# A change to a kernel

A Trainium2 kernel in Tile for eight cores. Each change is traced through the code before it is run; then its result is given, and at the end why.

## The inputs

From the reference program:

~~~python
kernel_name = 'mk_macaron_d2_jaxref_r8_bb349e'
~~~

The reference program's inputs, by name, type and shape, before any split over the cores:

~~~text
L0_attn_x: bfloat16 [16, 256, 128]
L0_attn_W_theta: bfloat16 [32, 128]
L0_attn_W_phi: bfloat16 [32, 128]
L0_attn_W_g: bfloat16 [128, 128]
L0_ffn_w1_w: bfloat16 [512, 128]
L0_ffn_w1_s: bfloat16 [512]
L0_ffn_w2_w: bfloat16 [512, 128]
L0_ffn_w2_s: bfloat16 [512]
L0_ffn_h1_w: bfloat16 [512, 512]
L0_ffn_h1_s: bfloat16 [512]
L0_ffn_h2_w: bfloat16 [512, 512]
L0_ffn_h2_s: bfloat16 [512]
L0_ffn_w3_w: bfloat16 [128, 512]
L0_ffn_w3_s: bfloat16 [128]
L1_attn_W_Q: bfloat16 [128, 128]
L1_attn_W_K: bfloat16 [128, 128]
L1_attn_W_V: bfloat16 [128, 128]
L1_attn_W_O: bfloat16 [128, 128]
L1_ffn_Wr: bfloat16 [8, 128]
L1_ffn_A: bfloat16 [8, 64, 128]
L1_ffn_Bw: bfloat16 [8, 128, 64]
~~~

## The kernel

This version passes the check below.

~~~python
import numpy as np
import ml_dtypes
from concourse import mybir
BF = mybir.dt.bfloat16
F32 = mybir.dt.float32
I32 = mybir.dt.int32
ACT = mybir.ActivationFunctionType
OP = mybir.AluOpType
AX = mybir.AxisListType
_SHARD = ("core_a", "core_b", "hbm")
SCALE = float(1.0 / np.sqrt(8.0))
SAFE = 75.0 * 75.0 * 8.0
def input_shard_spec():
    return {"L0_attn_x": (_SHARD, None, None)}
def _consts():
    p = np.arange(128)
    ident = np.eye(128)
    rot = np.zeros((128, 128))
    rot[p[1::2], p[0::2]] = -1.0
    rot[p[0::2], p[1::2]] = 1.0
    mneg = np.where(p[None, :] > p[:, None], -1e30, 0.0)
    blk = (p[None, :] // 8 == p[:, None] // 8).astype(np.float32)
    sel = np.repeat(p[:, None, None] % 32 == np.arange(4)[None, :, None], 128, axis=2).reshape(128, 512)
    b = np.concatenate([ident, rot, blk, np.zeros((128, 128)), mneg, sel], axis=1).astype(ml_dtypes.bfloat16)
    onehot = 0.25 * (p[:, None] // 16 == np.arange(8)[None, :])
    half = (p[:, None] // 8 % 4 == np.arange(4)[None, :])
    k = (p % 8) // 2
    inv = 10000.0 ** (-2.0 * k / 8.0)
    ang = np.arange(256)[None, :] * inv[:, None]
    f = np.concatenate([onehot, half, np.cos(ang), np.sin(ang)], axis=1).astype(np.float32)
    return b, f
def kernel(tc, ins, outs):
    nc = tc.nc
    out = outs[0]
    cb_np, cf_np = _consts()
    cb_d = nc.inline_tensor(cb_np, name="cbf")
    cf_d = nc.inline_tensor(cf_np, name="cff")
    with (
        tc.sbuf_pool(name="wp", bufs=1) as wp,
        tc.sbuf_pool(name="ap", bufs=2) as sp,
        tc.psum_pool(name="rp", bufs=1) as rp,
        tc.psum_pool(name="pp", bufs=6) as pp,
    ):
        def psum(dt=F32):
            return pp.tile([128, 512 if dt == F32 else 1024], dt, name="ps", tag="ps")
        x_sb = wp.tile([128, 4, 128], BF, name="x_sb")
        idt = wp.tile([128, 128], BF, name="idt")
        cb = wp.tile([128, 1152], BF, name="cb")
        cf = wp.tile([128, 524], F32, name="cf")
        sc = wp.tile([128, 17], BF, name="sc")
        w1n = wp.tile([128, 4, 128], BF, name="w1n")
        w2n = wp.tile([128, 4, 128], BF, name="w2n")
        h1n = wp.tile([128, 4, 512], BF, name="h1n")
        h2n = wp.tile([128, 4, 512], BF, name="h2n")
        w3n = wp.tile([128, 512], BF, name="w3n")
        wth = wp.tile([128, 128], BF, name="wth")
        wph = wp.tile([128, 128], BF, name="wph")
        wgn = wp.tile([128, 128], BF, name="wgn")
        wqn = wp.tile([128, 4, 128], BF, name="wqn")
        ann = wp.tile([128, 4, 128], BF, name="ann")
        bwn = wp.tile([128, 8, 64], BF, name="bwn")
        wrn = wp.tile([128, 128], BF, name="wrn")
        nmT = [wp.tile([128, 256], BF, name=f"nmT{b}") for b in range(2)]
        vag = [wp.tile([128, 2, 16, 9], BF, name=f"vag{b}") for b in range(2)]
        ident = idt[:]
        rot, blk = cb[:, 128:256], cb[:, 256:384]
        mneg = cb[:, 384:640]
        sel = cb[:, 640:1152].rearrange("p (j s) -> p j s", j=4)
        onehot, m4 = cf[:, 0:8], cf[:, 8:12]
        cossin = cf[:, 12:524]
        neghalf = wp.tile([128, 2], F32, name="neghalf")
        rows4 = lambda a: a[:, :].rearrange("(p t) i -> p t i", t=4)
        scol = lambda n: ins[f"L0_ffn_{n}_s"][:].rearrange("(p t) -> p t", t=4)
        nc.sync.dma_start(out=x_sb[:].rearrange("p (b t) f -> p b t f", b=2),
                          in_=ins["L0_attn_x"][:, :, :].rearrange("b (p t) f -> p b t f", p=128))
        nc.scalar.dma_start(out=sc[:, 0:4], in_=scol("w1"))
        nc.sync.dma_start(out=w1n[:], in_=rows4(ins["L0_ffn_w1_w"]))
        nc.scalar.dma_start(out=sc[:, 4:8], in_=scol("w2"))
        nc.scalar.dma_start(out=w2n[:], in_=rows4(ins["L0_ffn_w2_w"]))
        nc.sync.dma_start(out=h1n[:], in_=rows4(ins["L0_ffn_h1_w"]))
        nc.scalar.dma_start(out=sc[:, 8:12], in_=scol("h1"))
        nc.scalar.dma_start(out=sc[:, 12:16], in_=scol("h2"))
        nc.sync.dma_start(out=h2n[:], in_=rows4(ins["L0_ffn_h2_w"]))
        nc.scalar.dma_start(out=sc[:, 16:17], in_=ins["L0_ffn_w3_s"][:].rearrange("(t p) -> p t", p=128))
        nc.sync.dma_start(out=w3n[:], in_=ins["L0_ffn_w3_w"][:, :])
        one = wp.tile([128, 128], BF, name="one")
        nc.gpsimd.memset(one[:], 1.0)
        nc.gpsimd.affine_select(out=idt[:], in_=one[:], pattern=[[1, 128]], compare_op=OP.is_equal,
                                fill=0.0, base=0, channel_multiplier=-1)
        nc.vector.memset(neghalf[:], -0.5)
        for t in (wth, wph, wrn):
            nc.gpsimd.memset(t[:], 0.0)
        def late_loads():
            nc.gpsimd.dma_start(out=wgn[:], in_=ins["L0_attn_W_g"][:, :])
            nc.gpsimd.dma_start(out=wph[0:32, :], in_=ins["L0_attn_W_phi"][:, :])
            nc.gpsimd.dma_start(out=wth[0:32, :], in_=ins["L0_attn_W_theta"][:, :])
            nc.sync.dma_start(out=cb[:], in_=cb_d[:, :])
            nc.sync.dma_start(out=ann[:], in_=ins["L1_ffn_A"][:, :, :].rearrange("e r h -> (e r) h").rearrange("(p t) h -> p t h", t=4))
            nc.sync.dma_start(out=bwn[:], in_=ins["L1_ffn_Bw"][:, :, :].rearrange("e h r -> h e r"))
            nc.gpsimd.dma_start(out=wrn[0:8, :], in_=ins["L1_ffn_Wr"][:, :])
            for i, n in enumerate("QKVO"):
                nc.sync.dma_start(out=wqn[:, i, :], in_=ins[f"L1_attn_W_{n}"][:, :])
            nc.sync.dma_start(out=cf[:], in_=cf_d[:, :])
            for b in range(2):
                nc.gpsimd.memset(nmT[b][:], 0.0)
                nc.gpsimd.memset(vag[b][:, :, :, 8:9], 1.0)
        resid = [rp.tile([128, 512], F32, name=f"resid{b}") for b in range(2)]
        def load_resid(b):
            for t in range(2):
                nc.tensor.matmul(resid[b][:, 128 * t:128 * t + 128], lhsT=ident, rhs=x_sb[:, 2 * b + t, :],
                                 start=(t == 0), stop=False, skip_group_check=True)
        def accum(b, t, lhsT, rhs):
            nc.tensor.matmul(resid[b][:, 128 * t:128 * t + 128], lhsT=lhsT, rhs=rhs,
                             start=False, stop=False, skip_group_check=True)
        def layernorm(b, src=None, natural=False):
            st = sp.tile([128, 2, 6], F32, name="st")
            mv = sp.tile([128, 2, 2], F32, name="mv")
            rs = sp.tile([128, 2], F32, name="rs")
            ve = sp.tile([128, 2], F32, name="ve")
            xc = sp.tile([128, 2, 128], F32, name="xc")
            xt = sp.tile([128, 2, 128], BF, name="xt")
            xn = sp.tile([128, 256], BF, name="xn", bufs=4)
            if src is None:
                src = [resid[b][:, 128 * t:128 * t + 128] for t in range(2)]
            for t in range(2):
                nc.vector.bn_stats(st[:, t, :], src[t])
            for t in range(2):
                nc.vector.bn_aggr(mv[:, t, :], st[:, t, :])
            nc.vector.tensor_scalar(ve[:], mv[:, :, 1], 1e-5, None, OP.add)
            nc.gpsimd.tensor_tensor(rs[:], ve[:], neghalf[:], OP.pow)
            for t in range(2):
                nc.vector.tensor_scalar(xc[:, t, :], src[t], mv[:, t, 0:1], None, OP.subtract)
            for t in range(2):
                nc.vector.tensor_scalar(xt[:, t, :], xc[:, t, :], rs[:, t:t + 1], None, OP.mult)
            ps = psum(BF)
            for t in range(2):
                nc.tensor.transpose(ps[:, 128 * t:128 * t + 128], xt[:, t, :], ident)
            if natural:
                nc.vector.tensor_copy(xn[:].rearrange("f (p t) -> f t p", t=2), ps[:, 0:256].rearrange("f (t p) -> f t p", t=2))
            else:
                nc.vector.tensor_copy(xn[:], ps[:, 0:256])
            return xn
        dg = wp.tile([128, 17, 128], BF, name="dg")
        wT = wp.tile([128, 8, 128], BF, name="wT")
        h1T = wp.tile([128, 4, 512], BF, name="h1T")
        h2T = wp.tile([128, 4, 512], BF, name="h2T")
        w3T = wp.tile([128, 4, 128], BF, name="w3T")
        wgT = wp.tile([128, 256], BF, name="wgT")
        wtT = wp.tile([128, 128], BF, name="wtT")
        bwT = wp.tile([128, 4, 128], BF, name="bwT")
        woT = wp.tile([128, 2, 128], BF, name="woT")
        wrT = wp.tile([128, 8], BF, name="wrT")
        wqT = wp.tile([128, 4, 128], BF, name="wqT")
        flat = lambda a: a.rearrange("p a b -> p (a b)")
        vcopy = nc.vector.tensor_copy
        scopy = nc.scalar.copy
        def diag(col, n):
            nc.vector.tensor_tensor(dg[:, col:col + n, :], idt[:].rearrange("p (o f) -> p o f", o=1).to_broadcast([128, n, 128]),
                                    sc[:, col:col + n].rearrange("p (n o) -> p n o", o=1).to_broadcast([128, n, 128]), OP.mult)
        def scaled_T(blocks, cols, dst, copy):
            ps = psum()
            for i, (blk_, c) in enumerate(zip(blocks, cols)):
                nc.tensor.matmul(ps[:, 128 * i:128 * i + 128], lhsT=blk_, rhs=dg[:, c, :], start=True, stop=True)
            copy(dst, ps[:, 0:128 * len(blocks)])
        shalf = lambda o, i: nc.scalar.mul(o, i, 0.5)
        def prep_w1():
            diag(0, 4)
            scaled_T([w1n[:, t, :] for t in range(4)], range(4), flat(wT[:, 0:4, :]), vcopy)
        def prep_w2():
            diag(4, 4)
            scaled_T([w2n[:, t, :] for t in range(4)], range(4, 8), flat(wT[:, 4:8, :]), shalf)
        def prep_h(nat, col, dst, copies):
            diag(col, 4)
            for k in range(4):
                scaled_T([nat[:, t, k::4] for t in range(4)], range(col, col + 4), dst[:, k, :], copies[k])
        def prep_w3():
            diag(16, 1)
            scaled_T([w3n[:, t::4] for t in range(4)], [16] * 4, flat(w3T[:]), shalf)
        def prep_a1():
            ps = psum(BF)
            for t, w in enumerate((wph, wgn, wth)):
                nc.tensor.transpose(ps[:, 128 * t:128 * t + 128], w[:], ident)
            nc.scalar.copy(wgT[:], ps[:, 0:256])
            nc.scalar.copy(wtT[:], ps[:, 256:384])
        def prep_l1():
            ps = psum(BF)
            bf = bwn[:].rearrange("p e r -> p (e r)")
            for t in range(4):
                nc.tensor.transpose(ps[:, 128 * t:128 * t + 128], bf[:, t::4], ident)
            for t, w in enumerate((wqn[:, 2, :], wqn[:, 3, :], wrn[:])):
                nc.tensor.transpose(ps[:, 512 + 128 * t:640 + 128 * t], w, ident)
            nc.scalar.copy(flat(bwT[:]), ps[:, 0:512])
            nc.scalar.copy(flat(woT[:]), ps[:, 512:768])
            nc.scalar.copy(wrT[:], ps[:, 768:776])
            pq = psum()
            for i in range(2):
                nc.tensor.matmul(pq[:, 256 * i:256 * i + 128], lhsT=wqn[:, i, :], rhs=ident, start=True, stop=True)
                nc.tensor.matmul(pq[:, 256 * i + 128:256 * i + 256], lhsT=wqn[:, i, :], rhs=rot, start=True, stop=True)
            nc.scalar.copy(flat(wqT[:]), pq[:])
        def ffn(xn, b):
            g = sp.tile([128, 4, 256], BF, name="g")
            for hf in range(2):
                pa, pb = psum(), psum()
                for i in range(2):
                    nc.tensor.matmul(pa[:, 256 * i:256 * i + 256], lhsT=wT[:, 2 * hf + i, :], rhs=xn[:], start=True, stop=True)
                for i in range(2):
                    nc.tensor.matmul(pb[:, 256 * i:256 * i + 256], lhsT=wT[:, 4 + 2 * hf + i, :], rhs=xn[:], start=True, stop=True)
                th = sp.tile([128, 512], F32, name="th", bufs=4)
                nc.scalar.activation(th[:], pa[:], ACT.Tanh, scale=0.5)
                nc.vector.scalar_tensor_tensor(th[:], th[:], 1.0, pa[:], OP.add, OP.mult)
                nc.vector.tensor_tensor(flat(g[:, 2 * hf:2 * hf + 2, :]), th[:], pb[:], OP.mult)
            def layer(src, wt, name):
                dst = sp.tile([128, 4, 256], BF, name=name)
                ps = [psum(), psum()]
                for kp in range(2):
                    for hf in range(2):
                        for kt in (2 * kp, 2 * kp + 1):
                            for i in range(2):
                                m = 2 * hf + i
                                nc.tensor.matmul(ps[hf][:, 256 * i:256 * i + 256], lhsT=wt[:, kt, 128 * m:128 * m + 128],
                                                 rhs=src[:, kt, :], start=(kt == 0 and i == 0), stop=(kt == 3), skip_group_check=True)
                        if kp == 1:
                            nc.scalar.activation(flat(dst[:, 2 * hf:2 * hf + 2, :]), ps[hf][:], ACT.Gelu)
                return dst
            a1 = layer(g, h1T, "a1")
            a2 = layer(a1, h2T, "a2")
            for kp in range(2):
                for t in range(2):
                    for kt in (2 * kp, 2 * kp + 1):
                        accum(b, t, a2[:, kt, 128 * t:128 * t + 128], w3T[:, kt, :])
        def attn1(xn, b):
            ps = psum()
            for t in range(2):
                nc.tensor.matmul(ps[:, 256 * t:256 * t + 256], lhsT=xn[:, 128 * t:128 * t + 128], rhs=wgT[:], start=True, stop=True)
            pg = sp.tile([128, 2, 256], BF, name="pg")
            nc.vector.tensor_copy(pg[:, 0, :], ps[:, 0:256])
            nc.scalar.copy(pg[:, 1, :], ps[:, 256:512])
            ps2 = psum()
            nc.tensor.matmul(ps2[:, 0:256], lhsT=wtT[:], rhs=xn[:], start=True, stop=True)
            tht = sp.tile([128, 256], BF, name="tht")
            nc.scalar.copy(tht[:], ps2[:, 0:256])
            ps3 = psum()
            for t in range(2):
                nc.tensor.matmul(ps3[:, 0:128], lhsT=pg[:, t, 0:128], rhs=pg[:, t, 128:256], start=(t == 0), stop=(t == 1))
            mm = sp.tile([128, 128], BF, name="mm")
            nc.vector.tensor_scalar(mm[:], ps3[:, 0:128], float(1.0 / np.sqrt(128.0)), None, OP.mult)
            for t in range(2):
                accum(b, t, tht[:, 128 * t:128 * t + 128], mm[:])
        def moe(xn, b):
            ps = psum()
            lg = ps[:, 0:8]
            nc.tensor.matmul(lg, lhsT=xn[:, 0:1].to_broadcast([128, 128]), rhs=wrT[:], start=True, stop=True)
            mx = sp.tile([128, 8], F32, name="mx")
            nc.vector.max(mx[:], lg)
            nm = sp.tile([128, 1], F32, name="nm")
            nc.vector.tensor_scalar(nm[:], mx[:, 0:1], mx[:, 1:2], -0.5, OP.add, OP.mult)
            tg = sp.tile([128, 8], F32, name="tg")
            nc.scalar.activation(tg[:], lg, ACT.Tanh, bias=nm[:])
            gm = sp.tile([128, 8], F32, name="gm")
            nc.vector.scalar_tensor_tensor(gm[:], lg, mx[:, 1:2], onehot, OP.is_ge, OP.mult)
            gs = sp.tile([128, 8], F32, name="gs")
            gate = sp.tile([128, 1], F32, name="gate")
            nc.vector.scalar_tensor_tensor(gs[:], tg[:], 1.0, gm[:], OP.add, OP.mult, accum_out=gate[:])
            bg = sp.tile([128, 4, 128], BF, name="bg")
            nc.vector.tensor_scalar(flat(bg[:]), flat(bwT[:]), gate[:], None, OP.mult)
            ps = psum()
            for t in range(4):
                nc.tensor.matmul(ps[:, 0:128], lhsT=ann[:, t, :], rhs=bg[:, t, :], start=(t == 0), stop=(t == 3))
            wm = sp.tile([128, 128], BF, name="wm")
            nc.vector.scalar_tensor_tensor(wm[:], ident, 0.5, ps[:, 0:128], OP.mult, OP.add)
            for t in range(2):
                accum(b, t, xn[:, 128 * t:128 * t + 128], wm[:])
        qk = [wp.tile([128, 2, 256], BF, name=f"qk{b}") for b in range(2)]
        km = [wp.tile([128, 4, 256], BF, name=f"km{b}") for b in range(2)]
        def qkv(xn, b):
            sq = sp.tile([128, 2, 256], BF, name="sqk")
            for i in range(2):
                ps = psum()
                for r in range(2):
                    nc.tensor.matmul(ps[:, 256 * r:256 * r + 256], lhsT=wqT[:, 2 * i + r, :], rhs=xn[:], start=True, stop=True)
                nc.scalar.square(sq[:, i, :], ps[:, 0:256])
                tmp = sp.tile([128, 512], F32, name="ropet")
                nc.vector.tensor_tensor(tmp[:], ps[:], cossin, OP.mult)
                nc.vector.tensor_tensor(qk[b][:, i, :], tmp[:, 0:256], tmp[:, 256:512], OP.add)
            pn = psum()
            nc.tensor.matmul(pn[:], lhsT=blk, rhs=flat(sq[:]), start=True, stop=True)
            nrm = sp.tile([128, 2], F32, name="nrm")
            nc.vector.tensor_reduce(nrm[:], pn[:].rearrange("p (i s) -> p i s", i=2), AX.X, OP.max)
            prb = sp.tile([128, 1], BF, name="prb")
            nc.vector.tensor_tensor(prb[:], nrm[:, 0:1], nrm[:, 1:2], OP.mult)
            pt = psum(BF)
            nc.tensor.transpose(pt[0:1, 0:128], prb[:], ident)
            bound = sp.tile([1, 1], F32, name="bound")
            nc.vector.tensor_reduce(bound[:], pt[0:1, 0:128], AX.X, OP.max)
            safe = sp.tile([1, 1], I32, name="safe")
            nc.vector.tensor_scalar(safe[:], bound[:], SAFE, None, OP.is_le)
            for j in range(4):
                nc.vector.tensor_scalar(km[b][:, j, :], qk[b][:, 1, :], m4[:, j:j + 1], None, OP.mult)
            pv = psum()
            for t in range(2):
                nc.tensor.matmul(pv[:, 128 * t:128 * t + 128], lhsT=xn[:, 128 * t:128 * t + 128], rhs=woT[:, 0, :], start=True, stop=True)
            nc.scalar.copy(vag[b][:, :, :, 0:8], pv[:, 0:256].rearrange("p (t h d) -> p t h d", t=2, d=8))
            rv = nc.values_load(safe[:], min_val=0, max_val=1)
            with tc.If(rv == 0):
                true_max(b)
        def true_max(b):
            mx = sp.tile([128, 2, 128], BF, name="mx1")
            nc.vector.memset(mx[:], 0.0)
            for g in range(4):
                r = slice(32 * g, 32 * g + 32)
                for j0, nj, qt in ((0, 4, 0), (0, 2, 1), (2, 2, 1)):
                    nk = 128 * (qt + 1)
                    ps = psum()
                    nc.tensor.matmul(ps[:], lhsT=ident, rhs=mneg[:, 256 - nk:256].rearrange("p (o s) -> p o s", o=1).to_broadcast([128, nj, nk]),
                                     start=True, stop=False, skip_group_check=True)
                    nc.tensor.matmul(ps[:], lhsT=qk[b][r, 0, 128 * qt:128 * qt + 128], rhs=km[b][r, j0:j0 + nj, 0:nk],
                                     start=False, stop=True, skip_group_check=True)
                    nc.vector.tensor_reduce(mx[:, qt, 32 * g + j0:32 * g + j0 + nj], ps[:].rearrange("p (j k) -> p j k", j=nj), AX.X, OP.max)
            pt = psum(BF)
            for t in range(2):
                nc.tensor.transpose(pt[:, 128 * t:128 * t + 128], mx[:, t, :], ident)
            nc.vector.tensor_scalar(nmT[b][:], pt[:, 0:256], -1.0, None, OP.mult)
        blocks = ((0, 0), (1, 1), (0, 1))
        on = [wp.tile([128, 2, 16, 8], BF, name=f"on{b}") for b in range(2)]
        def softmax_v(b):
            po = psum()
            first = True
            for kt, qt in blocks:
                pt = sp.tile([128, 16, 128], BF, name=f"p{kt}{qt}")
                banks = [psum() for _ in range(4)]
                for j in range(4):
                    for g in range(4):
                        r = slice(32 * g, 32 * g + 32)
                        o = banks[g][:, 128 * j:128 * j + 128]
                        nc.tensor.matmul(o, lhsT=sel[r, j, :], rhs=nmT[b][r, 128 * qt:128 * qt + 128], start=True, stop=False)
                    for g in range(4):
                        r = slice(32 * g, 32 * g + 32)
                        o = banks[g][:, 128 * j:128 * j + 128]
                        nc.tensor.matmul(o, lhsT=km[b][r, j, 128 * kt:128 * kt + 128],
                                         rhs=qk[b][r, 0, 128 * qt:128 * qt + 128], start=False, stop=True)
                for g in range(4):
                    dst = pt[:, 4 * g:4 * g + 4, :]
                    nc.scalar.activation(dst, banks[g][:].rearrange("p (j k) -> p j k", j=4), ACT.Exp, scale=SCALE)
                    if kt == qt:
                        nc.gpsimd.affine_select(out=dst, in_=dst, pattern=[[0, 4], [1, 128]], compare_op=OP.is_ge,
                                                fill=0.0, base=0, channel_multiplier=-1)
                for h in range(16):
                    nc.tensor.matmul(po[:, 256 * qt + 9 * h:256 * qt + 9 * h + 9], lhsT=pt[:, h, :], rhs=vag[b][:, kt, h, :],
                                     start=first, stop=False, skip_group_check=True)
                    first = False
            po4 = po[:].rearrange("p (t s) -> p t s", t=2)[:, :, 0:144].rearrange("p t (h d) -> p t h d", d=9)
            rec = sp.tile([128, 2, 16, 1], F32, name="rec")
            for t in range(2):
                nc.vector.reciprocal(rec[:, t], po4[:, t, :, 8:9])
                nc.vector.tensor_tensor(on[b][:, t], po4[:, t, :, 0:8], rec[:, t].to_broadcast([128, 16, 8]), OP.mult)
        def wo(b):
            pt2 = psum(BF)
            for t in range(2):
                nc.tensor.transpose(pt2[:, 128 * t:128 * t + 128], on[b][:, t].rearrange("p h d -> p (h d)"), ident)
            oT = sp.tile([128, 256], BF, name="oT")
            nc.vector.tensor_copy(oT[:], pt2[:, 0:256])
            for t in range(2):
                accum(b, t, oT[:, t::2], woT[:, 1, :])
        mine = wp.tile([128, 2, 256], BF, name="mine")
        every = wp.tile([128, 2, 8, 256], BF, name="every")
        def finish_batch(b):
            wo(b)
            moe(layernorm(b), b)
            nc.vector.tensor_copy(mine[:, b, :], resid[b][:, 0:256])
        xn0 = layernorm(0, [x_sb[:, t, :] for t in range(2)])
        prep_w1()
        prep_w2()
        prep_h(h1n, 8, h1T, (vcopy, scopy, vcopy, scopy))
        xn1 = layernorm(1, [x_sb[:, 2 + t, :] for t in range(2)])
        prep_h(h2n, 12, h2T, (scopy, vcopy, scopy, vcopy))
        load_resid(0)
        load_resid(1)
        prep_w3()
        late_loads()
        ffn(xn0, 0)
        prep_a1()
        attn1(layernorm(0), 0)
        ffn(xn1, 1)
        ffn(layernorm(0), 0)
        attn1(layernorm(1), 1)
        prep_l1()
        moe(layernorm(0), 0)
        qkv(layernorm(0, natural=True), 0)
        ffn(layernorm(1), 1)
        moe(layernorm(1), 1)
        softmax_v(0)
        qkv(layernorm(1, natural=True), 1)
        finish_batch(0)
        softmax_v(1)
        finish_batch(1)
        with tc.collective(replica_groups=[list(range(8))], shared_outs=[every[:, 0], every[:, 1]], sems=2) as cc:
            for b in range(2):
                recv = cc.sems[b]
                cc.remote_dma_broadcast_einops(every[:, b], mine[:, b, :], remote_sem=recv, repeat="R p f -> S p R f")
            for b in range(2):
                cc.wait_inc(cc.sems[b], 16, acquire=[every[:, b]])
                nc.sync.dma_start(out=out[:, :, :].rearrange("(r b) (p t) f -> p b r (t f)", r=8, p=128)[:, b], in_=every[:, b])
~~~

## The check

Each version is built for the chip and then run in the instruction-level simulator with its race detector on. The run must end, and the outputs must be finite and agree with the reference within bounds. A version can fail by a data race, a semaphore race, a deadlock, NaN or inf, wrong values, a read of memory that it has not written, or a refusal by the build. The simulator fills memory that was never written with NaN and refuses most reads of bytes that still belong to an earlier tile. Tile gives a tile its slot at its first write; tiles of one tag take their slots in the order in which the code first writes them, while other ready work may be reordered; a deadlock over slots is found when the kernel is built. The race detector takes semaphore waits and drains, with what follows from them, as order. Queue order serves between TensorE's matmuls and transposes, except in the row-tile case below; on another engine it does not order a compute instruction's write after an earlier compute instruction's read, whatever the distance. It also counts as data races, when nothing orders them, two engines on one PSUM bank and 32-partition quadrant, reads included; two matmuls from different row tiles of one tiling mode into one bank and quadrant; and two Pool instructions in which different Q7 cores both read or both write the same 16 partitions, the cores being counted from each operand's start partition. A wait on an engine's compute instruction covers its earlier compute instructions. Most reads of SBUF or PSUM bytes last written under another tensor's name are refused, padding included.

## Change 1, to the kernel above

~~~diff
--- before.py
+++ after.py
@@ -37,9 +37,9 @@
     cf_d = nc.inline_tensor(cf_np, name="cff")
     with (
         tc.sbuf_pool(name="wp", bufs=1) as wp,
-        tc.sbuf_pool(name="ap", bufs=2) as sp,
+        tc.sbuf_pool(name="ap", bufs=3) as sp,
         tc.psum_pool(name="rp", bufs=1) as rp,
-        tc.psum_pool(name="pp", bufs=6) as pp,
+        tc.psum_pool(name="pp", bufs=7) as pp,
     ):
         def psum(dt=F32):
             return pp.tile([128, 512 if dt == F32 else 1024], dt, name="ps", tag="ps")
@@ -73,24 +73,24 @@
         scol = lambda n: ins[f"L0_ffn_{n}_s"][:].rearrange("(p t) -> p t", t=4)
         nc.sync.dma_start(out=x_sb[:].rearrange("p (b t) f -> p b t f", b=2),
                           in_=ins["L0_attn_x"][:, :, :].rearrange("b (p t) f -> p b t f", p=128))
-        nc.scalar.dma_start(out=sc[:, 0:4], in_=scol("w1"))
+        for i, n in enumerate(("w1", "w2", "h1", "h2")):
+            nc.scalar.dma_start(out=sc[:, 4 * i:4 * i + 4], in_=scol(n))
+        nc.scalar.dma_start(out=sc[:, 16:17], in_=ins["L0_ffn_w3_s"][:].rearrange("(t p) -> p t", p=128))
         nc.sync.dma_start(out=w1n[:], in_=rows4(ins["L0_ffn_w1_w"]))
-        nc.scalar.dma_start(out=sc[:, 4:8], in_=scol("w2"))
-        nc.scalar.dma_start(out=w2n[:], in_=rows4(ins["L0_ffn_w2_w"]))
+        nc.sync.dma_start(out=w2n[:], in_=rows4(ins["L0_ffn_w2_w"]))
         nc.sync.dma_start(out=h1n[:], in_=rows4(ins["L0_ffn_h1_w"]))
-        nc.scalar.dma_start(out=sc[:, 8:12], in_=scol("h1"))
-        nc.scalar.dma_start(out=sc[:, 12:16], in_=scol("h2"))
         nc.sync.dma_start(out=h2n[:], in_=rows4(ins["L0_ffn_h2_w"]))
-        nc.scalar.dma_start(out=sc[:, 16:17], in_=ins["L0_ffn_w3_s"][:].rearrange("(t p) -> p t", p=128))
         nc.sync.dma_start(out=w3n[:], in_=ins["L0_ffn_w3_w"][:, :])
         one = wp.tile([128, 128], BF, name="one")
         nc.gpsimd.memset(one[:], 1.0)
         nc.gpsimd.affine_select(out=idt[:], in_=one[:], pattern=[[1, 128]], compare_op=OP.is_equal,
                                 fill=0.0, base=0, channel_multiplier=-1)
         nc.vector.memset(neghalf[:], -0.5)
-        for t in (wth, wph, wrn):
-            nc.gpsimd.memset(t[:], 0.0)
+        warm = wp.tile([128, 1], BF, name="warm")
+        nc.scalar.activation(warm[:], neghalf[:, 0:1], ACT.Gelu)
         def late_loads():
+            for t in (wth, wph, wrn):
+                nc.gpsimd.memset(t[:], 0.0)
             nc.gpsimd.dma_start(out=wgn[:], in_=ins["L0_attn_W_g"][:, :])
             nc.gpsimd.dma_start(out=wph[0:32, :], in_=ins["L0_attn_W_phi"][:, :])
             nc.gpsimd.dma_start(out=wth[0:32, :], in_=ins["L0_attn_W_theta"][:, :])
@@ -104,14 +104,12 @@
             for b in range(2):
                 nc.gpsimd.memset(nmT[b][:], 0.0)
                 nc.gpsimd.memset(vag[b][:, :, :, 8:9], 1.0)
-        resid = [rp.tile([128, 512], F32, name=f"resid{b}") for b in range(2)]
-        def load_resid(b):
-            for t in range(2):
-                nc.tensor.matmul(resid[b][:, 128 * t:128 * t + 128], lhsT=ident, rhs=x_sb[:, 2 * b + t, :],
-                                 start=(t == 0), stop=False, skip_group_check=True)
+        resid = rp.tile([128, 4, 128], F32, name="resid")
+        def load_resid():
+            for i in range(4):
+                nc.tensor.matmul(resid[:, i, :], lhsT=ident, rhs=x_sb[:, i, :], start=(i == 0), stop=False, skip_group_check=True)
         def accum(b, t, lhsT, rhs):
-            nc.tensor.matmul(resid[b][:, 128 * t:128 * t + 128], lhsT=lhsT, rhs=rhs,
-                             start=False, stop=False, skip_group_check=True)
+            nc.tensor.matmul(resid[:, 2 * b + t, :], lhsT=lhsT, rhs=rhs, start=False, stop=False, skip_group_check=True)
         def layernorm(b, src=None, natural=False):
             st = sp.tile([128, 2, 6], F32, name="st")
             mv = sp.tile([128, 2, 2], F32, name="mv")
@@ -121,24 +119,30 @@
             xt = sp.tile([128, 2, 128], BF, name="xt")
             xn = sp.tile([128, 256], BF, name="xn", bufs=4)
             if src is None:
-                src = [resid[b][:, 128 * t:128 * t + 128] for t in range(2)]
+                src = [resid[:, 2 * b + t, :] for t in range(2)]
             for t in range(2):
                 nc.vector.bn_stats(st[:, t, :], src[t])
+            yield 0.4
             for t in range(2):
                 nc.vector.bn_aggr(mv[:, t, :], st[:, t, :])
             nc.vector.tensor_scalar(ve[:], mv[:, :, 1], 1e-5, None, OP.add)
             nc.gpsimd.tensor_tensor(rs[:], ve[:], neghalf[:], OP.pow)
+            yield 0.4
             for t in range(2):
                 nc.vector.tensor_scalar(xc[:, t, :], src[t], mv[:, t, 0:1], None, OP.subtract)
+            yield 0.75
             for t in range(2):
                 nc.vector.tensor_scalar(xt[:, t, :], xc[:, t, :], rs[:, t:t + 1], None, OP.mult)
+            yield 0.45
             ps = psum(BF)
             for t in range(2):
                 nc.tensor.transpose(ps[:, 128 * t:128 * t + 128], xt[:, t, :], ident)
+            yield 0.35
             if natural:
                 nc.vector.tensor_copy(xn[:].rearrange("f (p t) -> f t p", t=2), ps[:, 0:256].rearrange("f (t p) -> f t p", t=2))
             else:
                 nc.vector.tensor_copy(xn[:], ps[:, 0:256])
+            yield 0.35
             return xn
         dg = wp.tile([128, 17, 128], BF, name="dg")
         wT = wp.tile([128, 8, 128], BF, name="wT")
@@ -154,8 +158,8 @@
         flat = lambda a: a.rearrange("p a b -> p (a b)")
         vcopy = nc.vector.tensor_copy
         scopy = nc.scalar.copy
-        def diag(col, n):
-            nc.vector.tensor_tensor(dg[:, col:col + n, :], idt[:].rearrange("p (o f) -> p o f", o=1).to_broadcast([128, n, 128]),
+        def diag(eng, col, n):
+            eng.tensor_tensor(dg[:, col:col + n, :], idt[:].rearrange("p (o f) -> p o f", o=1).to_broadcast([128, n, 128]),
                                     sc[:, col:col + n].rearrange("p (n o) -> p n o", o=1).to_broadcast([128, n, 128]), OP.mult)
         def scaled_T(blocks, cols, dst, copy):
             ps = psum()
@@ -163,18 +167,11 @@
                 nc.tensor.matmul(ps[:, 128 * i:128 * i + 128], lhsT=blk_, rhs=dg[:, c, :], start=True, stop=True)
             copy(dst, ps[:, 0:128 * len(blocks)])
         shalf = lambda o, i: nc.scalar.mul(o, i, 0.5)
-        def prep_w1():
-            diag(0, 4)
-            scaled_T([w1n[:, t, :] for t in range(4)], range(4), flat(wT[:, 0:4, :]), vcopy)
-        def prep_w2():
-            diag(4, 4)
-            scaled_T([w2n[:, t, :] for t in range(4)], range(4, 8), flat(wT[:, 4:8, :]), shalf)
-        def prep_h(nat, col, dst, copies):
-            diag(col, 4)
-            for k in range(4):
-                scaled_T([nat[:, t, k::4] for t in range(4)], range(col, col + 4), dst[:, k, :], copies[k])
+        def prep_w(nat, col, dst, copy):
+            scaled_T([nat[:, t, :] for t in range(4)], range(col, col + 4), dst, copy)
+        def prep_h(nat, col, dst, k, copy):
+            scaled_T([nat[:, t, k::4] for t in range(4)], range(col, col + 4), dst[:, k, :], copy)
         def prep_w3():
-            diag(16, 1)
             scaled_T([w3n[:, t::4] for t in range(4)], [16] * 4, flat(w3T[:]), shalf)
         def prep_a1():
             ps = psum(BF)
@@ -197,112 +194,152 @@
                 nc.tensor.matmul(pq[:, 256 * i:256 * i + 128], lhsT=wqn[:, i, :], rhs=ident, start=True, stop=True)
                 nc.tensor.matmul(pq[:, 256 * i + 128:256 * i + 256], lhsT=wqn[:, i, :], rhs=rot, start=True, stop=True)
             nc.scalar.copy(flat(wqT[:]), pq[:])
-        def ffn(xn, b):
+        def ffn(xn, b, mid=()):
+            mid = iter(mid)
             g = sp.tile([128, 4, 256], BF, name="g")
+            pab = []
             for hf in range(2):
                 pa, pb = psum(), psum()
-                for i in range(2):
-                    nc.tensor.matmul(pa[:, 256 * i:256 * i + 256], lhsT=wT[:, 2 * hf + i, :], rhs=xn[:], start=True, stop=True)
-                for i in range(2):
-                    nc.tensor.matmul(pb[:, 256 * i:256 * i + 256], lhsT=wT[:, 4 + 2 * hf + i, :], rhs=xn[:], start=True, stop=True)
-                th = sp.tile([128, 512], F32, name="th", bufs=4)
+                for p_, o in ((pa, 0), (pb, 4)):
+                    for i in range(2):
+                        nc.tensor.matmul(p_[:, 256 * i:256 * i + 256], lhsT=wT[:, o + 2 * hf + i, :], rhs=xn[:], start=True, stop=True)
+                pab.append((pa, pb))
+                if hf == 0:
+                    yield 0.4
+                th = sp.tile([128, 512], F32, name="th")
                 nc.scalar.activation(th[:], pa[:], ACT.Tanh, scale=0.5)
+                if hf == 0:
+                    yield 0.2
+                pab[hf] += (th,)
+            yield 0.45
+            for hf in range(2):
+                pa, pb, th = pab[hf]
                 nc.vector.scalar_tensor_tensor(th[:], th[:], 1.0, pa[:], OP.add, OP.mult)
+                yield 0.6
                 nc.vector.tensor_tensor(flat(g[:, 2 * hf:2 * hf + 2, :]), th[:], pb[:], OP.mult)
-            def layer(src, wt, name):
-                dst = sp.tile([128, 4, 256], BF, name=name)
+                yield 0.6
+                next(mid, lambda: None)()
+            def layer(src, wt, name, ps, first, act):
+                dst = sp.tile([128, 4, 256], BF, name=name) if first else None
+                for hf in range(2):
+                    for kt in ((0, 1) if first else (2, 3)):
+                        for i in range(2):
+                            m = 2 * hf + i
+                            nc.tensor.matmul(ps[hf][:, 256 * i:256 * i + 256], lhsT=wt[:, kt, 128 * m:128 * m + 128],
+                                             rhs=src[:, kt, :], start=(kt == 0 and i == 0), stop=(kt == 3), skip_group_check=True)
+                    if not first:
+                        nc.scalar.activation(flat(act[:, 2 * hf:2 * hf + 2, :]), ps[hf][:], ACT.Gelu)
+                    yield 0.5
+                return dst
+            src = g
+            for wt, name in ((h1T, "a1"), (h2T, "a2")):
                 ps = [psum(), psum()]
-                for kp in range(2):
-                    for hf in range(2):
-                        for kt in (2 * kp, 2 * kp + 1):
-                            for i in range(2):
-                                m = 2 * hf + i
-                                nc.tensor.matmul(ps[hf][:, 256 * i:256 * i + 256], lhsT=wt[:, kt, 128 * m:128 * m + 128],
-                                                 rhs=src[:, kt, :], start=(kt == 0 and i == 0), stop=(kt == 3), skip_group_check=True)
-                        if kp == 1:
-                            nc.scalar.activation(flat(dst[:, 2 * hf:2 * hf + 2, :]), ps[hf][:], ACT.Gelu)
-                return dst
-            a1 = layer(g, h1T, "a1")
-            a2 = layer(a1, h2T, "a2")
+                dst = yield from layer(src, wt, name, ps, True, None)
+                yield from layer(src, wt, name, ps, False, dst)
+                next(mid, lambda: None)()
+                yield 0.3
+                src = dst
             for kp in range(2):
                 for t in range(2):
                     for kt in (2 * kp, 2 * kp + 1):
-                        accum(b, t, a2[:, kt, 128 * t:128 * t + 128], w3T[:, kt, :])
+                        accum(b, t, src[:, kt, 128 * t:128 * t + 128], w3T[:, kt, :])
+                yield 0.45
         def attn1(xn, b):
-            ps = psum()
+            ps, ps2 = psum(), psum()
             for t in range(2):
                 nc.tensor.matmul(ps[:, 256 * t:256 * t + 256], lhsT=xn[:, 128 * t:128 * t + 128], rhs=wgT[:], start=True, stop=True)
+            nc.tensor.matmul(ps2[:, 0:256], lhsT=wtT[:], rhs=xn[:], start=True, stop=True)
+            yield 0.4
             pg = sp.tile([128, 2, 256], BF, name="pg")
             nc.vector.tensor_copy(pg[:, 0, :], ps[:, 0:256])
             nc.scalar.copy(pg[:, 1, :], ps[:, 256:512])
-            ps2 = psum()
-            nc.tensor.matmul(ps2[:, 0:256], lhsT=wtT[:], rhs=xn[:], start=True, stop=True)
             tht = sp.tile([128, 256], BF, name="tht")
             nc.scalar.copy(tht[:], ps2[:, 0:256])
+            yield 0.5
             ps3 = psum()
             for t in range(2):
                 nc.tensor.matmul(ps3[:, 0:128], lhsT=pg[:, t, 0:128], rhs=pg[:, t, 128:256], start=(t == 0), stop=(t == 1))
+            yield 0.35
             mm = sp.tile([128, 128], BF, name="mm")
             nc.vector.tensor_scalar(mm[:], ps3[:, 0:128], float(1.0 / np.sqrt(128.0)), None, OP.mult)
+            yield 0.35
             for t in range(2):
                 accum(b, t, tht[:, 128 * t:128 * t + 128], mm[:])
+            yield 0.35
         def moe(xn, b):
             ps = psum()
             lg = ps[:, 0:8]
             nc.tensor.matmul(lg, lhsT=xn[:, 0:1].to_broadcast([128, 128]), rhs=wrT[:], start=True, stop=True)
+            yield 0.25
             mx = sp.tile([128, 8], F32, name="mx")
             nc.vector.max(mx[:], lg)
             nm = sp.tile([128, 1], F32, name="nm")
             nc.vector.tensor_scalar(nm[:], mx[:, 0:1], mx[:, 1:2], -0.5, OP.add, OP.mult)
+            yield 0.4
             tg = sp.tile([128, 8], F32, name="tg")
             nc.scalar.activation(tg[:], lg, ACT.Tanh, bias=nm[:])
             gm = sp.tile([128, 8], F32, name="gm")
             nc.vector.scalar_tensor_tensor(gm[:], lg, mx[:, 1:2], onehot, OP.is_ge, OP.mult)
+            yield 0.35
             gs = sp.tile([128, 8], F32, name="gs")
             gate = sp.tile([128, 1], F32, name="gate")
             nc.vector.scalar_tensor_tensor(gs[:], tg[:], 1.0, gm[:], OP.add, OP.mult, accum_out=gate[:])
+            yield 0.2
             bg = sp.tile([128, 4, 128], BF, name="bg")
             nc.vector.tensor_scalar(flat(bg[:]), flat(bwT[:]), gate[:], None, OP.mult)
+            yield 0.4
             ps = psum()
             for t in range(4):
                 nc.tensor.matmul(ps[:, 0:128], lhsT=ann[:, t, :], rhs=bg[:, t, :], start=(t == 0), stop=(t == 3))
+            yield 0.55
             wm = sp.tile([128, 128], BF, name="wm")
             nc.vector.scalar_tensor_tensor(wm[:], ident, 0.5, ps[:, 0:128], OP.mult, OP.add)
+            yield 0.35
             for t in range(2):
                 accum(b, t, xn[:, 128 * t:128 * t + 128], wm[:])
+            yield 0.35
         qk = [wp.tile([128, 2, 256], BF, name=f"qk{b}") for b in range(2)]
         km = [wp.tile([128, 4, 256], BF, name=f"km{b}") for b in range(2)]
         def qkv(xn, b):
             sq = sp.tile([128, 2, 256], BF, name="sqk")
+            pss = [psum(), psum()]
             for i in range(2):
-                ps = psum()
                 for r in range(2):
-                    nc.tensor.matmul(ps[:, 256 * r:256 * r + 256], lhsT=wqT[:, 2 * i + r, :], rhs=xn[:], start=True, stop=True)
-                nc.scalar.square(sq[:, i, :], ps[:, 0:256])
-                tmp = sp.tile([128, 512], F32, name="ropet")
-                nc.vector.tensor_tensor(tmp[:], ps[:], cossin, OP.mult)
-                nc.vector.tensor_tensor(qk[b][:, i, :], tmp[:, 0:256], tmp[:, 256:512], OP.add)
+                    nc.tensor.matmul(pss[i][:, 256 * r:256 * r + 256], lhsT=wqT[:, 2 * i + r, :], rhs=xn[:], start=True, stop=True)
+            yield 0.4
+            tmps = [sp.tile([128, 512], F32, name="ropet") for _ in range(2)]
+            for i in range(2):
+                nc.scalar.square(sq[:, i, :], pss[i][:, 0:256])
+                nc.vector.tensor_tensor(tmps[i][:], pss[i][:], cossin, OP.mult)
+                yield 0.5
             pn = psum()
             nc.tensor.matmul(pn[:], lhsT=blk, rhs=flat(sq[:]), start=True, stop=True)
+            pv = psum()
+            for t in range(2):
+                nc.tensor.matmul(pv[:, 128 * t:128 * t + 128], lhsT=xn[:, 128 * t:128 * t + 128], rhs=woT[:, 0, :], start=True, stop=True)
+            nc.vector.tensor_tensor(qk[b][:, 1, :], tmps[1][:, 0:256], tmps[1][:, 256:512], OP.add)
+            nc.scalar.copy(vag[b][:, :, :, 0:8], pv[:, 0:256].rearrange("p (t h d) -> p t h d", t=2, d=8))
+            yield 0.4
             nrm = sp.tile([128, 2], F32, name="nrm")
             nc.vector.tensor_reduce(nrm[:], pn[:].rearrange("p (i s) -> p i s", i=2), AX.X, OP.max)
+            yield 0.6
             prb = sp.tile([128, 1], BF, name="prb")
             nc.vector.tensor_tensor(prb[:], nrm[:, 0:1], nrm[:, 1:2], OP.mult)
             pt = psum(BF)
             nc.tensor.transpose(pt[0:1, 0:128], prb[:], ident)
+            nc.vector.tensor_tensor(qk[b][:, 0, :], tmps[0][:, 0:256], tmps[0][:, 256:512], OP.add)
+            yield 0.4
             bound = sp.tile([1, 1], F32, name="bound")
             nc.vector.tensor_reduce(bound[:], pt[0:1, 0:128], AX.X, OP.max)
             safe = sp.tile([1, 1], I32, name="safe")
             nc.vector.tensor_scalar(safe[:], bound[:], SAFE, None, OP.is_le)
             for j in range(4):
                 nc.vector.tensor_scalar(km[b][:, j, :], qk[b][:, 1, :], m4[:, j:j + 1], None, OP.mult)
-            pv = psum()
-            for t in range(2):
-                nc.tensor.matmul(pv[:, 128 * t:128 * t + 128], lhsT=xn[:, 128 * t:128 * t + 128], rhs=woT[:, 0, :], start=True, stop=True)
-            nc.scalar.copy(vag[b][:, :, :, 0:8], pv[:, 0:256].rearrange("p (t h d) -> p t h d", t=2, d=8))
+            yield 0.9
             rv = nc.values_load(safe[:], min_val=0, max_val=1)
             with tc.If(rv == 0):
                 true_max(b)
+            yield 0.6
         def true_max(b):
             mx = sp.tile([128, 2, 128], BF, name="mx1")
             nc.vector.memset(mx[:], 0.0)
@@ -320,83 +357,150 @@
             for t in range(2):
                 nc.tensor.transpose(pt[:, 128 * t:128 * t + 128], mx[:, t, :], ident)
             nc.vector.tensor_scalar(nmT[b][:], pt[:, 0:256], -1.0, None, OP.mult)
-        blocks = ((0, 0), (1, 1), (0, 1))
         on = [wp.tile([128, 2, 16, 8], BF, name=f"on{b}") for b in range(2)]
         def softmax_v(b):
             po = psum()
-            first = True
-            for kt, qt in blocks:
-                pt = sp.tile([128, 16, 128], BF, name=f"p{kt}{qt}")
-                banks = [psum() for _ in range(4)]
+            started = []
+            def scores(pt, kt, qt, gp):
+                banks = [psum(), psum()]
+                gs = (2 * gp, 2 * gp + 1)
                 for j in range(4):
-                    for g in range(4):
-                        r = slice(32 * g, 32 * g + 32)
-                        o = banks[g][:, 128 * j:128 * j + 128]
-                        nc.tensor.matmul(o, lhsT=sel[r, j, :], rhs=nmT[b][r, 128 * qt:128 * qt + 128], start=True, stop=False)
-                    for g in range(4):
-                        r = slice(32 * g, 32 * g + 32)
-                        o = banks[g][:, 128 * j:128 * j + 128]
-                        nc.tensor.matmul(o, lhsT=km[b][r, j, 128 * kt:128 * kt + 128],
-                                         rhs=qk[b][r, 0, 128 * qt:128 * qt + 128], start=False, stop=True)
-                for g in range(4):
+                    for s_ in range(2):
+                        for g in gs:
+                            r = slice(32 * g, 32 * g + 32)
+                            o = banks[g - 2 * gp][:, 128 * j:128 * j + 128]
+                            if s_ == 0:
+                                nc.tensor.matmul(o, lhsT=sel[r, j, :], rhs=nmT[b][r, 128 * qt:128 * qt + 128], start=True, stop=False)
+                            else:
+                                nc.tensor.matmul(o, lhsT=km[b][r, j, 128 * kt:128 * kt + 128],
+                                                 rhs=qk[b][r, 0, 128 * qt:128 * qt + 128], start=False, stop=True)
+                for g in gs:
                     dst = pt[:, 4 * g:4 * g + 4, :]
-                    nc.scalar.activation(dst, banks[g][:].rearrange("p (j k) -> p j k", j=4), ACT.Exp, scale=SCALE)
+                    nc.scalar.activation(dst, banks[g - 2 * gp][:].rearrange("p (j k) -> p j k", j=4), ACT.Exp, scale=SCALE)
                     if kt == qt:
                         nc.gpsimd.affine_select(out=dst, in_=dst, pattern=[[0, 4], [1, 128]], compare_op=OP.is_ge,
                                                 fill=0.0, base=0, channel_multiplier=-1)
-                for h in range(16):
+            def av(pt, kt, qt, hs=range(16)):
+                for h in hs:
                     nc.tensor.matmul(po[:, 256 * qt + 9 * h:256 * qt + 9 * h + 9], lhsT=pt[:, h, :], rhs=vag[b][:, kt, h, :],
-                                     start=first, stop=False, skip_group_check=True)
-                    first = False
+                                     start=not started, stop=False, skip_group_check=True)
+                    started.append(1)
+            pt2 = psum(BF)
+            oT = sp.tile([128, 256], BF, name="oT")
             po4 = po[:].rearrange("p (t s) -> p t s", t=2)[:, :, 0:144].rearrange("p t (h d) -> p t h d", d=9)
             rec = sp.tile([128, 2, 16, 1], F32, name="rec")
-            for t in range(2):
+            def norm(t):
                 nc.vector.reciprocal(rec[:, t], po4[:, t, :, 8:9])
                 nc.vector.tensor_tensor(on[b][:, t], po4[:, t, :, 0:8], rec[:, t].to_broadcast([128, 16, 8]), OP.mult)
-        def wo(b):
-            pt2 = psum(BF)
-            for t in range(2):
+                yield 0.6
                 nc.tensor.transpose(pt2[:, 128 * t:128 * t + 128], on[b][:, t].rearrange("p h d -> p (h d)"), ident)
-            oT = sp.tile([128, 256], BF, name="oT")
-            nc.vector.tensor_copy(oT[:], pt2[:, 0:256])
+                yield 0.3
+                nc.vector.tensor_copy(oT[:, 128 * t:128 * t + 128], pt2[:, 128 * t:128 * t + 128])
+                yield 0.25
+            pts = {n: sp.tile([128, 16, 128], BF, name=f"p{n}", bufs=2) for n in ("00", "11", "01")}
+            scores(pts["00"], 0, 0, 0)
+            yield 0.95
+            scores(pts["00"], 0, 0, 1)
+            yield 0.95
+            scores(pts["11"], 1, 1, 0)
+            yield 0.95
+            scores(pts["11"], 1, 1, 1)
+            yield 0.95
+            av(pts["00"], 0, 0)
+            scores(pts["01"], 0, 1, 0)
+            yield 0.6
+            yield from norm(0)
+            scores(pts["01"], 0, 1, 1)
+            yield 0.5
+            av(pts["11"], 1, 1)
+            av(pts["01"], 0, 1, range(8))
+            yield 1.4
+            av(pts["01"], 0, 1, range(8, 16))
+            yield 0.5
+            yield from norm(1)
             for t in range(2):
                 accum(b, t, oT[:, t::2], woT[:, 1, :])
+            yield 0.35
         mine = wp.tile([128, 2, 256], BF, name="mine")
         every = wp.tile([128, 2, 8, 256], BF, name="every")
-        def finish_batch(b):
-            wo(b)
-            moe(layernorm(b), b)
-            nc.vector.tensor_copy(mine[:, b, :], resid[b][:, 0:256])
-        xn0 = layernorm(0, [x_sb[:, t, :] for t in range(2)])
-        prep_w1()
-        prep_w2()
-        prep_h(h1n, 8, h1T, (vcopy, scopy, vcopy, scopy))
-        xn1 = layernorm(1, [x_sb[:, 2 + t, :] for t in range(2)])
-        prep_h(h2n, 12, h2T, (scopy, vcopy, scopy, vcopy))
-        load_resid(0)
-        load_resid(1)
-        prep_w3()
-        late_loads()
-        ffn(xn0, 0)
-        prep_a1()
-        attn1(layernorm(0), 0)
-        ffn(xn1, 1)
-        ffn(layernorm(0), 0)
-        attn1(layernorm(1), 1)
-        prep_l1()
-        moe(layernorm(0), 0)
-        qkv(layernorm(0, natural=True), 0)
-        ffn(layernorm(1), 1)
-        moe(layernorm(1), 1)
-        softmax_v(0)
-        qkv(layernorm(1, natural=True), 1)
-        finish_batch(0)
-        softmax_v(1)
-        finish_batch(1)
+        def send(b):
+            nc.vector.tensor_copy(mine[:, b, :], resid[:, 2 * b:2 * b + 2, :].rearrange("p t f -> p (t f)"))
+            cc.remote_dma_broadcast_einops(every[:, b], mine[:, b, :], remote_sem=cc.sems[b], repeat="R p f -> S p R f")
+        def startup():
+            nop = psum()
+            for _ in range(24):
+                nc.tensor.matmul(nop[:, 0:128], lhsT=ident, rhs=ident, start=True, stop=True)
+            load_resid()
+            ln0 = layernorm(0, [x_sb[:, t, :] for t in range(2)])
+            ln1 = layernorm(1, [x_sb[:, 2 + t, :] for t in range(2)])
+            for _ in range(3):
+                next(ln0)
+            diag(nc.vector, 0, 4)
+            diag(nc.gpsimd, 8, 4)
+            next(ln0)
+            diag(nc.vector, 4, 4)
+            next(ln0)
+            prep_w(w1n, 0, flat(wT[:, 0:4, :]), scopy)
+            prep_w(w2n, 4, flat(wT[:, 4:8, :]), shalf)
+            for _ in range(2):
+                next(ln1)
+            diag(nc.gpsimd, 12, 4)
+            next(ln0)
+            diag(nc.vector, 16, 1)
+            for _ in range(2):
+                next(ln1)
+            return ln0, ln1
+        def finish(gen):
+            try:
+                while True:
+                    next(gen)
+            except StopIteration as e:
+                return e.value
+        def chain0(ln):
+            xn = finish(ln)
+            prep_h(h1n, 8, h1T, 0, vcopy)
+            prep_h(h1n, 8, h1T, 1, scopy)
+            f = ffn(xn, 0, [lambda: (prep_h(h2n, 12, h2T, 0, scopy), prep_h(h2n, 12, h2T, 1, scopy)),
+                            lambda: (prep_h(h2n, 12, h2T, 2, vcopy), prep_h(h2n, 12, h2T, 3, scopy)), prep_w3, prep_a1])
+            yield next(f)
+            prep_h(h1n, 8, h1T, 2, vcopy)
+            prep_h(h1n, 8, h1T, 3, scopy)
+            yield from f
+            xn = yield from layernorm(0)
+            yield from attn1(xn, 0)
+            xn = yield from layernorm(0)
+            yield from ffn(xn, 0, [prep_l1])
+            yield from tail(0)
+        def chain1(ln):
+            xn = yield from ln
+            yield 7.0
+            yield from ffn(xn, 1)
+            xn = yield from layernorm(1)
+            yield from attn1(xn, 1)
+            xn = yield from layernorm(1)
+            yield from ffn(xn, 1)
+            yield from tail(1)
+        def tail(b):
+            xn = yield from layernorm(b)
+            yield from moe(xn, b)
+            xn = yield from layernorm(b, natural=True)
+            yield from qkv(xn, b)
+            yield from softmax_v(b)
+            xn = yield from layernorm(b)
+            yield from moe(xn, b)
+            send(b)
         with tc.collective(replica_groups=[list(range(8))], shared_outs=[every[:, 0], every[:, 1]], sems=2) as cc:
-            for b in range(2):
-                recv = cc.sems[b]
-                cc.remote_dma_broadcast_einops(every[:, b], mine[:, b, :], remote_sem=recv, repeat="R p f -> S p R f")
+            ET = mybir.EngineType
+            with tc.manual_schedule(engines={ET.PE, ET.Activation, ET.DVE, ET.Pool}):
+                lns = startup()
+                late_loads()
+                chains = [[0.0, 0, chain0(lns[0])], [0.5, 1, chain1(lns[1])]]
+                while chains:
+                    c = min(chains, key=lambda c: c[:2])
+                    try:
+                        c[0] += next(c[2])
+                    except StopIteration:
+                        chains.remove(c)
             for b in range(2):
                 cc.wait_inc(cc.sems[b], 16, acquire=[every[:, b]])
                 nc.sync.dma_start(out=out[:, :, :].rearrange("(r b) (p t) f -> p b r (t f)", r=8, p=128)[:, b], in_=every[:, b])
~~~

### Trace

1. The diff, hunk by hunk.
 - Pools: `ap` bufs 2→3, `pp` bufs 6→7.
 - Loads: the scale DMAs are regrouped and `w2n` moves to sync. A `warm` Gelu is added. The memsets of `wth`, `wph`, `wrn` move into `late_loads`.
 - `resid`: two banks become one tile `[128, 4, 128]`.
 - `layernorm`, `ffn`, `attn1`, `moe`, `qkv`, `softmax_v` become generators with yields.
 - `diag` takes an engine, and the prep functions are split.
 - `th` loses bufs=4.
 - `softmax_v` uses two banks at a time; `wo` is folded in through `norm(t)`.
 - A scheduler loop runs two chains in `tc.manual_schedule`, with `send(b)` inside the collective.

2. PSUM space. `resid` is 4·128·4 = 2048 bytes, one bank. `pp` takes 7, so the total is 8 of 8. SBUF: the third copy of the `ap` tags adds a few tens of KiB (`p00`, `p11`, `p01` stay at 2). The `wp` tiles come to roughly 60 KiB, so 208 KiB is far off.

3. Does one shared bank for `resid` break accumulation? `load_resid` has `start=(i == 0)` only. The Trainium skill's PSUM page says a first matmul with the flag clears the whole bank's bits over the written quadrants. Blocks i = 1..3 therefore find clear bits and overwrite, and every `accum` has `start=False`, so it adds. No later start lands in this bank, and matmuls complete in program order. Closed.

4. Does DVE reading batch 0's columns collide with PE accumulating batch 1? Both are in one bank, but also in one tile. Tile serializes any two engines on one bank of one tensor. The same covers `norm(0)` reading `po` before `av(pts["11"], ...)` writes it again, and `pt2`, half copied before its second transpose. This costs time only.

5. Slots under fixed order: can the two chains need more than 7 `ps` tiles? One `ffn` holds 4 (`pa`, `pb` twice), so two at once would need 8. The yields give virtual times. `layernorm` sums to 2.7 and `ffn` to 3.45 + 4.6 + 0.9 = 8.95, with four tiles live from offset 0.6 to 1.05. `attn1` is 1.95 and `moe` 2.85.

6. Chain 0: ffn at 0, layernorm 8.95, attn1 11.65, layernorm 13.6, ffn 16.3, tail 25.25, moe 27.95, layernorm 30.8, qkv 33.5, softmax 37.8. Chain 1: transposes at 0.5, copy at 0.85, then `yield 7.0` from 1.2, so ffn at 8.2, layernorm 17.15, attn1 19.85, layernorm 21.8, ffn 24.5, tail 33.45, moe 36.15, layernorm 39.0, qkv 41.7, softmax 46.0.

7. The four-tile windows start at 0.6 and 16.9 (chain 0) and at 8.8 and 25.1 (chain 1).
 - At 0.6 the other chain holds one transpose tile: 5.
 - At 8.8 chain 0 is past its last layer and at its accumulations; its next transposes come at 10.95: 4.
 - At 16.9 chain 1 is in its last accumulations: 4. `prep_l1` at 18.55 adds `ps` and `pq` to `pa1`, `pb1`: 4.
 - At 25.1 chain 0 is in its last accumulations, and its layernorm from 25.25 takes no `ps` tile until 27.25: 4.

8. Softmax. `po` is first written at 41.6 and last read at 45.75; `pt2` lives from 42.8 to 46.65. At 43.35 `scores(pts["01"], 0, 1, 1)` adds two banks while chain 1's qkv holds `pn` (43.1 to 43.5): 5. At 45.4 chain 1 meets its `If` with `po` and `pt2` live; `true_max` releases each `ps` by a reduce in the same block, and 5 slots are left. Chain 1's own `po` and `pt2` meet only chain 0's layernorm and moe. No first write needs a slot whose last reader is later in the order.

9. SBUF tags. `th` has 3 slots and one ffn holds 2; the tanh windows of the chains do not overlap. `ropet` has 3, two per qkv, and the qkvs run at 33.5 and 41.7. `xn` has 4, with one or two live per chain. `g`, `a1`, `a2` need at most one per chain. `p00`, `p11`, `p01` have 2 slots, one per batch. Closed.

10. Are producers ahead of consumers in program order? `h1T` k = 0,1 are made before the first ffn segment and k = 2,3 after `yield next(f)`; its first reader is at 3.45. The `mid` list fires at 2.25, 3.45, 5.45 (end of a1's `layer`) and 7.75 (end of a2's): h2 halves, h2 rest, `prep_w3`, `prep_a1`. a2's layer starts at 5.75 and `w3T` is read at 8.05. `wgT` and `wtT` are read at 11.65. `prep_l1` runs at 18.55, before moe at 27.95. All `dg` columns are written in `startup`: 0–8 and 16 on DVE, 8–16 on Pool. `late_loads` writes `cb`, `cf`, `vag` ones and `nmT` zeros before the chains.

11. Layernorm nexts. `ln0` gets 3+1+1+1 = 6, through the copy, and `finish` returns `xn`. `ln1` gets 4, so its transposes and copy run in chain 1. Pool's `pow` for each is traced before `xt` reads `rs`.

12. New operands. `diag(nc.gpsimd, ...)` multiplies SBUF tiles with broadcast inputs and touches no PSUM. All operands start at partition 0, so each Q7 core keeps its own 16 partitions. `warm` reads `neghalf`, memset just before. The `nop` tile is only written, by PE; queue order covers its successor in the slot.

13. Row tiles in `scores`: groups 2gp and 2gp+1 use separate tiles, hence separate banks. Within a bank, block j is finished (sel, then km) before j+1 starts, so the bit clear harms no open group. A reused bank waits for the Exp that read it, which waited for the earlier row tile.

14. `layer` splits kt 0,1 and 2,3 into two calls over the same `ps`; start is only at kt = 0, i = 0, and `dst` passes as `act`. The sums equal the earlier ones. In `norm`, `oT` halves are both copied before `oT[:, t::2]` is read. In `qkv`, `qk[b][:, 1, :]` is added before `km`, and `qk[b][:, 0, :]` before the `If`.

15. Collective: `cc` is bound when `send` runs. `mine[:, b, :]` is written by DVE and read by the broadcast through Tile's dependency; nothing else writes it. Each batch has its own semaphore with the same count of 16, and `every` is read only after its wait. The broadcast for batch 0 comes earlier, but nothing before it uses `every`. Whether `tc.If` inside `manual_schedule` has a further builder rule is not shown.

16. Weighing: no fault follows from the printed lines. The riskiest new access is the shared 7-slot `ps` rotation under a fixed order, closed by `yield 7.0`, which keeps the four-tile ffn windows apart (peak 5). Next is the shared `resid` bank, closed by `start=(i == 0)` and Tile's bank tracking. The forecast is a pass.

Verdict before the run: it passes the check (chance of passing: 80 in 100).

### Result

The version deadlocked.

~~~text
concourse.bass_interp.DeadlockException: Deadlock detected!
Tile ps_1231 (needed by I-1228, BassTileConditionalBlock from kernel.py::340) is waiting for a slot of tag 'ps' (without tag= or offset=, a tile's tag is its name) of pool 'pp' (bufs=7); only 2 of that tag's slots are held (by ps_967, ps_968), but this control-flow block can't start until as many are free as its body uses.
If the tiles on a line above must be live at the same time, raise bufs= for their tag or give some of them another tag.
Core 0, ins I-1283, InstReciprocal from kernel.py::393 deadlocked waiting for instruction I-1228, BassTileConditionalBlock from kernel.py::340 to start in instruction I-1283
Core 0, ins I-1284, InstTensorTensor from kernel.py::394 deadlocked waiting for instruction I-1283, InstReciprocal from kernel.py::393 to complete in instruction I-1284
Core 0, ins I-1294, InstMatmult from kernel.py::373 deadlocked waiting for instruction I-1282, InstTensorScalarPtr from kernel.py::359 to complete in instruction I-1294
Core 0, ins I-1294, InstMatmult from kernel.py::373 deadlocked waiting for instruction I-1228, BassTileConditionalBlock from kernel.py::340 to start in instruction I-1294
Core 0, ins I-1294, InstMatmult from kernel.py::373 deadlocked waiting for instruction I-1280, InstMatmult from kernel.py::358 to start in instruction I-1294
Core 0, ins I-1295, InstMatmult from kernel.py::373 deadlocked waiting for instruction I-1282, InstTensorScalarPtr from kernel.py::359 to complete in instruction I-1295
Core 0, ins I-1295, InstMatmult from kernel.py::373 deadlocked waiting for instruction I-1294, InstMatmult from kernel.py::373 to start in instruction I-1295
Core 0, ins I-1296, InstMatmult from kernel.py::375 deadlocked waiting for instruction I-1295, InstMatmult from kernel.py::373 to start in instruction I-1296
Core 0, ins I-1296, InstMatmult from kernel.py::375 deadlocked waiting for instruction I-1294, InstMatmult from kernel.py::373 to start in instruction I-1296
[cut]
~~~

## Trying a fix

The message says the `If` block I-1228 waits for `ps` slots with 2 of 7 held, by ps_967 and ps_968, so its body wants more than five. `true_max` makes 13 `ps` tiles, twelve score tiles and `pt`, so it likely claims all 7; step 8 took five as enough. By the yields, `qkv(xn, 1)` meets its `If` at 45.4. Batch 0's `po`, written at 41.6, is read by `norm(1)` at 45.75, and its `pt2` lives until 46.65; these are likely the two holders. I-1283, the reciprocal, waits for I-1228 to start: a cycle. Interleaving `softmax_v(0)` with `qkv(xn, 1)` set it off. The rest is cut. A repair must stop the block needing slots that the other chain holds. A tag of its own does so at both `If`s and keeps the interleaving.

~~~diff
--- before.py
+++ after.py
@@ -40,8 +40,8 @@
         tc.sbuf_pool(name="ap", bufs=3) as sp,
         tc.psum_pool(name="rp", bufs=1) as rp,
-        tc.psum_pool(name="pp", bufs=7) as pp,
+        tc.psum_pool(name="pp", bufs=6) as pp,
     ):
-        def psum(dt=F32):
-            return pp.tile([128, 512 if dt == F32 else 1024], dt, name="ps", tag="ps")
+        def psum(dt=F32, tag="ps", bufs=6):
+            return pp.tile([128, 512 if dt == F32 else 1024], dt, name=tag, tag=tag, bufs=bufs)
         x_sb = wp.tile([128, 4, 128], BF, name="x_sb")
         idt = wp.tile([128, 128], BF, name="idt")
@@ -348,5 +348,5 @@
                 for j0, nj, qt in ((0, 4, 0), (0, 2, 1), (2, 2, 1)):
                     nk = 128 * (qt + 1)
-                    ps = psum()
+                    ps = psum(tag="tm", bufs=1)
                     nc.tensor.matmul(ps[:], lhsT=ident, rhs=mneg[:, 256 - nk:256].rearrange("p (o s) -> p o s", o=1).to_broadcast([128, nj, nk]),
                                      start=True, stop=False, skip_group_check=True)
@@ -354,5 +354,5 @@
                                      start=False, stop=True, skip_group_check=True)
                     nc.vector.tensor_reduce(mx[:, qt, 32 * g + j0:32 * g + j0 + nj], ps[:].rearrange("p (j k) -> p j k", j=nj), AX.X, OP.max)
-            pt = psum(BF)
+            pt = psum(BF, tag="tm", bufs=1)
             for t in range(2):
                 nc.tensor.transpose(pt[:, 128 * t:128 * t + 128], mx[:, t, :], ident)
~~~

The block now uses only `tm`, which nothing outside it holds, so `po` and `pt2` cannot stop it. Inside, each `tm` tile is reduced or copied before the next is written, so one slot serves. PSUM stays full: 1 + 6 + 1 = 8 banks. The new risk is six `ps` slots; the recount by yields peaks at five, at 0.6, 43.35 and 51.55. A second fault hidden by the build deadlock, in the collective or the fixed order, remains possible. Chance of passing: 80 in 100.

The patched version passed the check.

The run confirms that, with `tm` its own tag, no block waits on `po` or `pt2`, and that six `ps` slots suffice; it proves no exact need, and the patched version was not run on a chip. The patch cures the fault for the check and keeps the interleaving. It gives up the change's seventh `ps` slot and makes `true_max` use one bank serially. A longer `yield 7.0` could instead put the copy at 46.65 before the `If`, but needs a new slot recount.

## Why change 1 failed

The rule comes from the message: a control-flow block "can't start until as many are free as its body uses". A slot that the other chain holds and gives back only behind the block cannot count towards that need.

The passing kernel also had 13 tiles in the body, with `bufs=6`, and it was built, so the block's need is not a plain 13: there it was at most 6. There `softmax_v(0)` traced every reader of `po` before `qkv(..., 1)`, and `wo` made `pt2` afterwards, so neither was held across the `If`.

On a chip. The build stops while the instructions are being ordered, so no program exists and nothing reaches a chip.

The trace in hindsight. Step 8 reached the exact place and closed it wrongly: "`true_max` releases each `ps` by a reduce in the same block, and 5 slots are left." It assumed that tiles inside the block take and return slots one at a time. Tile treats an `If` as a discrete scheduling unit, and the message says the block needs its slots free before it starts. The 13 `psum()` calls in `true_max` were never counted against the 5.

Its close, that no first write needs a slot whose last reader is later in the order, was therefore false. The times of steps 6 and 8 hold when recounted, and the reader of `po` that they place behind the `If` was enough to show it.

Step 16 inherits the error: "peak 5" leaves the block's demand out. The patched version passed with six `ps` slots, so the peak of the rotation outside the block was not the fault. Step 15 raised a possible rule for `tc.If` inside `manual_schedule` but looked no further.

Step 2 overstates the SBUF growth: the third copies of the `ap` tags come to about 15 KiB per partition, less 2 KiB that `th` gives back, not a few tens of KiB. Its conclusion that SBUF has room is unaffected.

To carry over. When a tile may stay live across a `tc.If`, as when a fixed instruction order interleaves chains around it, count every tile of a tag that the block's body makes (if they outnumber the tag's `bufs`, assume that the block wants every slot), and compare the block's need with the slots left by tiles whose last readers come after it. Slots freed by reads inside the body do not justify counting its tiles one at a time.
